# A change to a kernel

A Trainium2 kernel in raw Bass. Each change is traced through the code before it is run; then its result is given, and at the end why.

## The inputs

From the reference program:

~~~python
kernel_name = 'mk_sandwich_d1_jaxref_r4_da72ca'
_drawn_inputs = setup_inputs
def setup_inputs(seed: int=0):
    np.random.seed(seed)
    _w = jnp.asarray
    def _L0_attn_setup():
        import jax, jax.numpy as jnp
        import numpy as np
        DIM = 256
        DIM_HEAD = 64
        HEADS = DIM // DIM_HEAD
        B, N = (2, 512)
        LN_EPS = 1e-05
        RMS_EPS = 1e-08
        def _rmsnorm(x, gamma):
            d = x.shape[-1]
            norm = jnp.linalg.norm(x, axis=-1, keepdims=True) * d ** (-0.5)
            return x / jnp.maximum(norm, RMS_EPS) * gamma
        def _layernorm(x, gamma, beta):
            mu = jnp.mean(x, axis=-1, keepdims=True)
            var = jnp.var(x, axis=-1, keepdims=True)
            return (x - mu) * jax.lax.rsqrt(var + LN_EPS) * gamma + beta
        key = jax.random.key(seed)
        ks = jax.random.split(key, 8)
        s = DIM ** (-0.5)
        return {'x': jax.random.normal(ks[0], (B, N, DIM), dtype=jnp.float32), 'ln_gamma': jnp.ones((DIM,), jnp.float32), 'ln_beta': jnp.zeros((DIM,), jnp.float32), 'q_gamma': jnp.ones((DIM_HEAD,), jnp.float32), 'k_gamma': jnp.ones((DIM_HEAD,), jnp.float32), 'w_q': jax.random.normal(ks[1], (DIM, DIM), jnp.float32) * s, 'w_k': jax.random.normal(ks[2], (DIM, DIM), jnp.float32) * s, 'w_v': jax.random.normal(ks[3], (DIM, DIM), jnp.float32) * s, 'w_o': jax.random.normal(ks[4], (DIM, DIM), jnp.float32) * s, 'b_o': jnp.zeros((DIM,), jnp.float32)}
    _L0_attn_in = _L0_attn_setup()
    def _L0_ffn_setup():
        import jax, jax.numpy as jnp
        import numpy as np
        B, S, H, E = (2, 2048, 256, 8)
        SCALE = 0.5
        key = jax.random.key(seed)
        k1, k2 = jax.random.split(key)
        x = jax.random.normal(k1, (B, S, H), dtype=jnp.float32)
        gate_w = jax.random.normal(k2, (E, H), dtype=jnp.float32) * 0.02
        coeff = SCALE * (1.0 + 0.05 * jnp.arange(E, dtype=jnp.float32))
        expert_w = coeff[:, None, None] * jnp.eye(H, dtype=jnp.float32)
        return {'x': x, 'gate_w': gate_w, 'expert_w': expert_w}
    _L0_ffn_in = _L0_ffn_setup()
    _d = {'L0_attn_x': _L0_attn_in['x'], 'L0_attn_ln_gamma': _L0_attn_in['ln_gamma'], 'L0_attn_ln_beta': _L0_attn_in['ln_beta'], 'L0_attn_q_gamma': _L0_attn_in['q_gamma'], 'L0_attn_k_gamma': _L0_attn_in['k_gamma'], 'L0_attn_w_q': _L0_attn_in['w_q'], 'L0_attn_w_k': _L0_attn_in['w_k'], 'L0_attn_w_v': _L0_attn_in['w_v'], 'L0_attn_w_o': _L0_attn_in['w_o'], 'L0_attn_b_o': _L0_attn_in['b_o'], 'L0_ffn_gate_w': _L0_ffn_in['gate_w'], 'L0_ffn_expert_w': _L0_ffn_in['expert_w']}
    _x0 = _d['L0_attn_x']
    _d['L0_attn_x'] = jax.random.normal(jax.random.fold_in(jax.random.key(seed), 1), (2, 2048, 256), dtype=_x0.dtype)
    del _x0
    return _d
def setup_inputs(seed=0):
    import zlib
    import numpy as np
    out = dict(_drawn_inputs(seed))
    spreads = {'L0_attn_ln_gamma': (1.0, 0.2),
     'L0_attn_ln_beta': (0.0, 0.1),
     'L0_attn_q_gamma': (1.0, 0.2),
     'L0_attn_k_gamma': (1.0, 0.2),
     'L0_attn_b_o': (0.0, 0.1)}
    factors = {}
    for name, (base, spread) in spreads.items():
        noise = np.random.default_rng([zlib.crc32(name.encode()), seed]).standard_normal(out[name].shape)
        drawn = base * np.exp(spread * noise) if base else spread * noise
        out[name] = jnp.asarray(drawn.astype(out[name].dtype))
    for name, factor in factors.items():
        out[name] = (out[name] * factor).astype(out[name].dtype)
    return out
~~~

## The kernel

This version passes the check below. Parts that the changes do not touch are left out, as marked.

~~~python
import math
from contextlib import ExitStack
import concourse.bass as bass
from concourse import mybir
def build(nc, x, wqkvT, woT, weT, wgT, ln_gamma, ln_beta, q_gamma, k_gamma, b_o, out):
    f32, f32r, f16, u32 = mybir.dt.float32, mybir.dt.float32r, mybir.dt.float16, mybir.dt.uint32
    ALU, ACT, AX = mybir.AluOpType, mybir.ActivationFunctionType, mybir.AxisListType
    P = 128
    NB, N, D = x.shape
    DH = q_gamma.shape[0]
    H = D // DH
    KH = D // P
    NE = wgT.shape[1]
    NT = N // P
    TG = 4
    NG = NT // TG
    QB = 1024
    NQB = N // QB
    QT = QB // P
    BANK = 512
    STEPS = NQB * NT
    LAG = 3
    NEF, NEP = 2, 4
    VW = DH + 1 + DH
    VS = VW + 1
    XR = 4
    LN_EPS, RMS_EPS = 1e-5, 1e-8
# ... lines 28 to 31 left out
    with ExitStack() as ctx:
        def sb(name, shape, dt):
            return ctx.enter_context(nc.sbuf_tensor(name, shape, dt))
        def sem(name):
            return ctx.enter_context(nc.semaphore(name))
        x_all = sb("x_all", [P, NB * NT, D], f32)
        wqkv_h, wqkv_l = (sb(n, [P, KH, 3 * D], f32r) for n in ("wqkv_h", "wqkv_l"))
        wo_h, wo_l = (sb(n, [P, KH, D], f32r) for n in ("wo_h", "wo_l"))
        we_h, we_l = (sb(n, [P, KH, NE * D], f32r) for n in ("we_h", "we_l"))
        wg_h, wg_l = (sb(n, [P, KH, NE], f32r) for n in ("wg_h", "wg_l"))
        q_T = sb("q_T", [P, H * N], f16)
        k_T = sb("k_T", [P, 2, H * N], f16)
        v_mm = sb("v_mm", [P, NT * H, VS], f16)
        attn = sb("attn", [P, H * NQB * QT, DH], f32)
        lsum = sb("lsum", [P, H * NQB * QT], f32)
        e_f = sb("e_f", [P, NEF, QB], f32)
# ... lines 48 to 53 stand in the diff
        qk_n = e_f32[:, 1536:1536 + 2 * D]
        e_h32 = e_h[:, :, :].rearrange("p s n -> p (s n)")
# ... lines 56 to 66 stand in the diff
        part = sb("part", [P, 4], f32)
        st = sb("st", [P, TG, 6], f32)
        mv = sb("mv", [P, TG, 2], f32)
        var, sd, rs = (sb(n, [P, TG], f32) for n in ("var", "sd", "rs"))
        ss, nr, nm, rn = (sb(n, [P, 2 * H], f32) for n in ("ss", "nr", "nm", "rn"))
        rcol = sb("rcol", [P, 2 * H], f32)
        qn2 = sb("qn2", [P, NT, H], f32)
        qmx = sb("qmx", [P, H], f32)
# ... lines 75 to 89 stand in the diff
        ps_S = [bank(0, 2), bank(2, 2)]
        ps_O = bank(4, 4).rearrange("p (b c) -> p b c", c=BANK)[:, :, 0:2 * VW].rearrange(
            "p b (q c) -> p b q c", c=VW)
        ps_T = bank(0, 2).rearrange("p (k c) -> p k c", k=KH)
        ps_QK = [bank(2), bank(3)]
        ps_V = [bank(4)[:, 0:D], bank(5)[:, 0:D]]
        ps_TQ = bank(6).bitcast(f16)[:, 0:H * P]
# ... lines 97 to 103 stand in the diff
        raw_wqkv = raw_q[:, 0:KH * 3 * D].rearrange("p (k n) -> p k n", k=KH)
        raw_wo = raw_q[:, KH * 3 * D:KH * 4 * D].rearrange("p (k n) -> p k n", k=KH)
        raw_wg = sb("raw_wg", [P, KH, NE], f32)
# ... lines 107 to 131 stand in the diff
        out_d = out.rearrange("b (t p) d -> p (b t) d", p=P)
        def spread(ap, axis, n):
            ap = ap.unsqueeze(axis)
            shape = list(ap.shape)
            shape[axis] = n
            return ap.to_broadcast(shape)
        ACT_H = set(range(0, STEPS, 2))
        block = ctx.enter_context(nc.Block())
        @block.sync
        def _(sp):
            sp.dma_start(x_all[:, 0:TG, :], x_d[:, 0:TG, :]).then_inc(s_x, 16)
            sp.dma_start(raw_wqkv, wqkvT.rearrange("(k p) n -> p k n", p=P)).then_inc(s_wq, 16)
            sp.dma_start(raw_wo, woT.rearrange("(k p) n -> p k n", p=P)).then_inc(s_wq, 16)
            with sp.Fori(1, NB * NG) as g:
                wait(sp, s_x, g * 16)
# ... lines 147 to 153 stand in the diff
        @block.gpsimd
        def _(pool):
            start_at_one(pool, "pool")
            for m in (ident, ident16):
                pool.memset(m[:, :], 0.0).then_inc(s_id, 1)
            pool.memset(ones[:, :], 1.0).then_inc(s_ones, 1)
            for e in range(NE):
                pool.memset(rank[:, e:e + 1], float(NE - e)).then_inc(s_rank, 1)
            for i in range(2 * H):
                pool.memset(rcol[:, i:i + 1], 1.0 if i < H else 1.0 / KSCALE).then_inc(s_rank, 1)
            pool.memset(v_mm[:, :, DH:DH + 1], 1.0).then_inc(s_ones, 1)
            wait(pool, s_id, 2)
            for m in (ident, ident16):
# ... lines 167 to 181 stand in the diff
            for col, src in ((gam, ln_gamma), (bet, ln_beta)):
                for k in range(KH):
                    act.dma_start(col[:, k:k + 1], src[k * P:(k + 1) * P].rearrange("(p o) -> p o", o=1)).then_inc(s_small, 16)
            for dst, src in ((gam_row, ln_gamma), (bet_row, ln_beta), (bo_row, b_o), (qg_row, q_gamma), (kg_row, k_gamma)):
                act.dma_start(dst[:, :], src.partition_broadcast(P)).then_inc(s_small, 16)
# ... lines 187 to 189 left out
            act.activation(wqkv_h[:, :, :], raw_wqkv, ACT.Copy).then_inc(s_wh, 1)
            act.activation(wo_h[:, :, :], raw_wo, ACT.Copy).then_inc(s_wh, 1)
            wait(act, s_small, 160)
            act.activation(wg_h[:, :, :], raw_wg[:, :, :], ACT.Copy).then_inc(s_wh, 1)
            act.activation(xhat[:, 0:KH, :], raw_wqkv[:, :, 2 * D:3 * D], ACT.Square, accum_out=part[:, 0:1]).then_inc(s_prepA, 1)
            act.activation(sq[:, 0:D], gam_row[:, :], ACT.Square, accum_out=part[:, 1:2]).then_inc(s_prepA, 1)
            act.activation(sq[:, D:2 * D], bet_row[:, :], ACT.Square, accum_out=part[:, 2:3]).then_inc(s_prepA, 1)
            wait(act, s_we, 16)
            act.activation(we_h[:, :, :], raw_we, ACT.Copy).then_inc(s_wh, 1)
            wait(act, s_prep, 6)
            act.activation(tmp[7], tmp[6], ACT.Sqrt).then_inc(s_prepA, 1)
            def ln_root(g):
                wait(act, s_var, g + 1)
                act.activation(sd[:, :], var[:, :], ACT.Sqrt).then_inc(s_sd, 1)
# ... lines 204 to 225 left out
            with act.Fori(0, NB) as b:
# ... lines 227 to 237 left out
                act.activation(nm[:, 0:H], bank(0)[:, 0:H], ACT.Sqrt).then_inc(s_mx, 1)
                wait(act, s_nb, 2 * b + 2)
                def exp_step(hh, h, k):
                    s = hh * STEPS + k
                    wait(act, s_S, s + 1)
                    if not (isinstance(h, int) and k < NEF):
                        wait(act, s_El, s - NEF + 1)
                    act.activation(e_f[:, k % NEF, :], ps_S[k % 2], ACT.Exp, bias=bias_of(h), scale=CESC).then_inc(s_E, 1)
                    if k in ACT_H:
                        if not (isinstance(h, int) and k < NEP):
                            wait(act, s_PV, s - NEP + 1)
                        act.activation(e_h[:, k % NEP, :], ps_S[k % 2], ACT.Exp, bias=bias_of(h), scale=CESC).then_inc(s_EhA, 1)
                def low_out(unit):
                    wait(act, s_PV, unit * NT + NT)
                    wait(act, s_Oev, 2 * unit)
                    act.activation(ov_l[:, :, :].rearrange("p (b q) d -> p b q d", q=2), ps_O[:, :, :, DH + 1:],
                                   ACT.Copy).then_inc(s_OL, 1)
                def bias_of(h):
                    return nbias[:, h:h + 1] if isinstance(h, int) else nbias[:, bass.ds(h, 1)]
                def head_act(b, h):
                    hh = b * H + h
                    for k in range(STEPS):
                        exp_step(hh, h, k)
                        if k % NT == LAG - 1 and not (isinstance(h, int) and k < NT):
                            low_out(hh * NQB + k // NT - 1)
                head_act(b, 0)
# ... lines 264 to 288 stand in the diff
            wait(dve, s_prepP, 1)
            wait(dve, s_prepA, 3)
            dve.tensor_scalar(tmp[4], part[:, 1:2], float(D), None, ALU.mult).then_inc(s_prep, 1)
            wait(dve, s_prep, 1)
            dve.tensor_tensor(tmp[5], tmp[4], part[:, 2:3], ALU.add).then_inc(s_prep, 1)
            wait(dve, s_prep, 2)
            dve.tensor_scalar(tmp[8], bank(0)[:, 0:1], 2.0, None, ALU.mult).then_inc(s_prep, 1)
            wait(dve, s_prep, 3)
            dve.tensor_tensor(tmp[9], tmp[5], tmp[8], ALU.mult).then_inc(s_prep, 1)
# ... lines 298 to 300 left out
            dve.tensor_scalar(tmp[6], tmp[10], 2.0 ** -28, None, ALU.mult).then_inc(s_prep, 1)
            wait(dve, s_small, 160)
            dve.tensor_tensor(gq[:, :], qg_row[:, :], kg_row[:, :], ALU.mult).then_inc(s_prep, 1)
            wait(dve, s_prep, 7)
            dve.tensor_reduce(tmp[0], gq[:, :], AX.X, ALU.max, apply_absolute_value=True).then_inc(s_prep, 1)
            wait(dve, s_prep, 8)
            dve.tensor_scalar(tmp[1], tmp[0], 1e-30, 1.0 / QMAX, ALU.max, ALU.mult).then_inc(s_prep, 1)
            wait(dve, s_prep, 9)
            dve.reciprocal(tmp[2], tmp[1]).then_inc(s_prep, 1)
            wait(dve, s_prepA, 4)
            dve.reciprocal(tmp[11], tmp[7]).then_inc(s_prep, 1)
# ... lines 312 to 315 left out
            dve.reciprocal(CIV, CV).then_inc(s_prep, 1)
            dve.reciprocal(tmp[3], CQ).then_inc(s_prep, 1)
            wait(dve, s_prep, 15)
            dve.tensor_scalar(CESC, tmp[3], 1.0 / (KSCALE * math.sqrt(DH)), None, ALU.mult).then_inc(s_prep, 1)
# ... lines 320 to 325 left out
            def link(ins):
                ins.then_inc(s_dve, 1)
                chain[0] += 1
            def follow():
                wait(dve, s_dve, chain[1] + chain[0])
# ... lines 331 to 386 left out
            with dve.Fori(0, NB) as b:
# ... lines 388 to 400 left out
                dve.tensor_scalar(qmD[:, :], ident[0:H, 0:H], qmT[:, 0:1], None, ALU.mult).then_inc(s_mxD, 1)
                wait(dve, s_mx, b + 1)
                dve.tensor_scalar(nbias[:, :], nm[:, 0:H], CESC, None, ALU.mult).then_inc(s_nb, 1)
                wait(dve, s_nb, 2 * b + 1)
                dve.tensor_scalar(nbias[:, :], nbias[:, :], -KSCALE * math.sqrt(DH), TOP, ALU.mult, ALU.add).then_inc(s_nb, 1)
                def parts(hh, h, k):
# ... lines 407 to 409 left out
                    if k in ACT_H:
                        wait(dve, s_EhA, hh * len(ACT_H) + k // 2 + 1)
                    else:
                        wait(dve, s_E, s + 1)
                        dve.tensor_copy(e_h[:, k % NEP, :], e_f[:, k % NEF, :]).then_inc(s_EhD, 1)
                        wait(dve, s_EhD, hh * (STEPS - len(ACT_H)) + k // 2 + 1)
                    dve.tensor_tensor(e_l[:, k % NEP, :], e_f[:, k % NEF, :], e_h[:, k % NEP, :], ALU.subtract).then_inc(s_El, 1)
                def sum_out(unit, local):
                    wait(dve, s_OL, unit + 1)
                    a = attn[:, bass.ds(local * QT, QT), :] if not isinstance(local, int) else attn[:, local * QT:local * QT + QT, :]
                    lv = lsum[:, bass.ds(local * QT, QT)] if not isinstance(local, int) else lsum[:, local * QT:local * QT + QT]
                    dve.tensor_tensor(a.rearrange("p (b q) d -> p b q d", q=2), ps_O[:, :, :, 0:DH],
                                      ov_l[:, :, :].rearrange("p (b q) d -> p b q d", q=2), ALU.add).then_inc(s_Oev, 1)
                    dve.tensor_copy(lv.rearrange("p (b q) -> p b q", q=2), ps_O[:, :, :, DH]).then_inc(s_Oev, 1)
                def head_dve(b, h):
                    hh = b * H + h
                    for k in range(STEPS):
                        if k % NT == LAG - 1 and not (isinstance(h, int) and k < NT):
                            u = k // NT - 1
                            sum_out(hh * NQB + u, h * NQB + u)
                        parts(hh, h, k)
                head_dve(b, 0)
# ... lines 432 to 537 stand in the diff
            def split_mm(dst, terms, start=True):
                n = len(terms)
                for i, (l, r) in enumerate(terms):
                    ins = pe.matmul(dst, l, r, start=(i == 0), stop=(i == n - 1))
                return ins
            wait(pe, s_ones, 1)
            wait(pe, s_prepA, 1)
            pe.matmul(bank(0)[:, 0:1], ones[:, :], part[:, 0:1], start=True, stop=True).then_inc(s_prepP, 1)
            wait(pe, s_id, 4)
            wait(pe, s_prep, 3)
            wait(pe, s_ws, 1)
            def transpose_group(g, done):
                for k in range(KH):
# ... lines 551 to 561 stand in the diff
                wait(pe, s_vl, n - 1 if t else n)
                split_mm(ps_QK[t % 2], three(t, wqkv_h, wqkv_l, 0, 2 * D))
                split_mm(ps_V[t % 2], three(t, wqkv_h, wqkv_l, 2 * D, 3 * D)).then_inc(s_P, 1)
            def transpose_qk(g, t):
# ... lines 566 to 571 left out
                for h in range(H):
                    for a in range(2):
                        ins = pe.transpose(ps_TK[:, (2 * h + a) * P:(2 * h + a + 1) * P],
                                           qk_s[:, H + h, a * DH:(a + 2) * DH], ident16[:, :])
                ins.then_inc(s_T2, 1)
            with pe.Fori(0, NB) as b:
                with pe.Fori(0, NG) as gi:
                    g = b * NG + gi
                    wait(pe, s_xh, g * TG + TG)
                    wait(pe, s_y, KH * g)
# ... lines 582 to 589 left out
                pe.transpose(bank(0)[0:H, 0:P], qmx[:, :], ident[:, :]).then_inc(s_mxT, 1)
# ... lines 591 to 595 left out
                def scores(hh, h, k):
                    s = hh * STEPS + k
                    qb, j = k // NT, k % NT
                    first = isinstance(h, int)
# ... lines 600 to 604 left out
                    for a in range(2):
# ... lines 606 to 609 left out
                        for c in range(QB // BANK):
                            at = qb * QB + c * BANK
                            qt = q_T[:, h * N + at:h * N + at + BANK] if first else q_T[:, bass.ds(h * N + at, BANK)]
                            ins = pe.matmul(ps_S[k % 2][:, c * BANK:(c + 1) * BANK], kt, qt, start=(a == 0), stop=(a == 1),
                                            skip_group_check=True)
                    nc.disable_value_cache = True
                    ins.then_inc(s_S, 1)
                def pv(hh, h, k, unit):
# ... lines 618 to 620 left out
                    if j == 0:
                        wait(pe, s_Oev, 2 * unit)
                    at = j * H + h
# ... lines 624 to 626 left out
                    for q in range(QT):
                        for e, w in ((e_h, VW), (e_l, DH + 1)):
                            ins = pe.matmul(ps_O[:, q // 2, q % 2, 0:w], e[:, k % NEP, q * P:(q + 1) * P], v(w),
# ... lines 630 to 632 left out
                    ins.then_inc(s_PV, 1)
                def head_pe(b, h):
                    hh = b * H + h
                    for k in range(STEPS):
                        scores(hh, h, k)
                        if k >= LAG:
                            pv(hh, h, k - LAG, hh * NQB + (k - LAG) // NT)
                        elif not isinstance(h, int):
                            pv(hh - 1, h - 1, STEPS + k - LAG, hh * NQB - 1)
                head_pe(b, 0)
                with pe.Fori(1, H) as h:
                    head_pe(b, h)
# ... lines 645 to 672 stand in the diff
    from concourse.bass_utils import run_bass_kernel_spmd
    def get(name):
        return np.asarray(inputs[name])
    we = get("L0_ffn_expert_w")
    arrays = {
        "x": get("L0_attn_x"),
        "wqkvT": np.concatenate([get("L0_attn_w_" + n).T for n in "qkv"], axis=1),
        "woT": get("L0_attn_w_o").T,
# ... lines 681 to 695 left out
~~~

## The check

Each version is built for the chip and then run in the instruction-level simulator with its race detector on. The run must end, and the outputs must be finite and agree with the reference within bounds. A version can fail by a data race, a semaphore race, a deadlock, NaN or inf, wrong values, a read of memory that it has not written, or a refusal by the build. The simulator fills memory that was never written with NaN and refuses most reads of bytes that still belong to an earlier tile.

## Change 1, to the kernel above

~~~diff
--- before.py
+++ after.py
@@ -48,6 +48,7 @@
         e_h, e_l = (sb(n, [P, NEP, QB], f16) for n in ("e_h", "e_l"))
         ov_l = sb("ov_l", [P, QT, DH], f32)
         y_h, y_l = (sb(n, [P, KH, TG * P], f32r) for n in ("y_h", "y_l"))
+        n_h, n_l = (sb(n, [P, KH, TG * P], f32r) for n in ("n_h", "n_l"))
         e_f32 = e_f[:, :, :].rearrange("p s n -> p (s n)")
         y_f = e_f32[:, 0:KH * TG * P].rearrange("p (k n) -> p k n", k=KH)
         sq = e_f32[:, 1024:1024 + 2 * D]
@@ -56,11 +57,18 @@
         xhat = e_h32[:, 0:2 * TG * D].bitcast(f32).rearrange("p (t d) -> p t d", d=D)
         qk_s = e_h32[:, 2048:2048 + 6 * H * DH].rearrange("p (h c) -> p h c", h=2 * H)
         q_sq = e_h32[:, 3584:3584 + 2 * D].bitcast(f32)
+        k32 = k_T[:, :, :].rearrange("p a n -> p (a n)").bitcast(f32)
+        q32 = q_T[:, :].bitcast(f32)
+        xa = q32[:, 0:TG * D].rearrange("p (t d) -> p t d", d=D)
+        xn = q32[:, TG * D:2 * TG * D].rearrange("p (t d) -> p t d", d=D)
+        xe = k32[:, 0:NT * D].rearrange("p (t d) -> p t d", d=D)
+        f_b = k32[:, NT * D:(NT + 2) * D].rearrange("p (i d) -> p i d", d=D)
         ident = sb("ident", [P, P], f32)
         ident16 = sb("ident16", [P, P], f16)
         ones = sb("ones", [P, P], f32)
         gam, bet = (sb(n, [P, KH], f32) for n in ("gam", "bet"))
-        gam_row, bet_row, bo_row = (sb(n, [P, D], f32) for n in ("gam_row", "bet_row", "bo_row"))
+        gam_row, bet_row = (e_f32[:, i * D:(i + 1) * D] for i in range(2))
+        bo_row = sb("bo_row", [P, D], f32)
         qg_row, kg_row = (sb(n, [P, DH], f32) for n in ("qg_row", "kg_row"))
         gq = sb("gq", [P, DH], f32)
         c_ = sb("c_", [P, 24], f32)
@@ -75,15 +83,14 @@
         qmT = sb("qmT", [H, 1], f32)
         qmD = sb("qmD", [H, H], f32)
         nbias = sb("nbias", [P, H], f32)
-        rl = sb("rl", [P, H, TG], f32)
+        rl = sb("rl", [P, H, NT], f32)
         gs = sb("gs", [P, TG, NE], f32)
         gm = sb("gm", [P, TG], f32)
         hot = sb("hot", [P, TG, NE], f32)
         rank = sb("rank", [P, NE], f32)
-        st2 = sb("st2", [P, 6], f32)
-        mv2 = sb("mv2", [P, 2], f32)
-        sc2 = sb("sc2", [P, 4], f32)
-        f_a, f_b = (sb(n, [P, D], f32) for n in ("f_a", "f_b"))
+        st5 = sb("st5", [P, TG, 6], f32)
+        mv5 = sb("mv5", [P, TG, 2], f32)
+        var5, sd5, rs5 = (sb(n, [P, TG], f32) for n in ("var5", "sd5", "rs5"))
         banks = ctx.enter_context(nc.psum_tensor("banks", [P, 8 * BANK], f32))
         def bank(i, n=1):
             return banks[:, i * BANK:(i + n) * BANK]
@@ -97,7 +104,8 @@
         ps_TK = bank(7).bitcast(f16)[:, 0:2 * H * P]
         ps_X = [bank(2 + i) for i in range(XR)]
         ps_Y = [bank(6), bank(7)]
-        ps_G = bank(6)[:, 0:TG * NE]
+        ps_T3 = bank(6, 2).rearrange("p (k c) -> p k c", k=KH)
+        ps_G = bank(0)[:, 0:TG * NE]
         raw_we = k_T[:, :, :].rearrange("p a n -> p (a n)").bitcast(f32)[:, 0:KH * NE * D].rearrange(
             "p (k n) -> p k n", k=KH)
         raw_q = q_T[:, :].bitcast(f32)
@@ -107,25 +115,31 @@
         CQ, CESC, CV, CIV = (c_[:, i:i + 1] for i in range(4))
         tmp = [c_[:, i:i + 1] for i in range(4, 16)]
         owned = {}
-        def sems(owner, names):
+        def sems(owner, names, first=1):
             made = [sem("s_" + n) for n in names.split()]
-            owned.setdefault(owner, []).extend(made)
+            owned.setdefault(owner, []).extend((m, first) for m in made)
             return made
+        def start_of(s):
+            return next((first for group in owned.values() for m, first in group if m is s), 0)
         def wait(eng, s, value):
-            eng.wait_ge(s, value + any(s is m for group in owned.values() for m in group))
+            eng.wait_ge(s, value + start_of(s))
         def start_at_one(eng, owner):
-            for s in owned.get(owner, []):
-                eng.sem_inc(s, 1)
+            for s, first in owned.get(owner, []):
+                eng.sem_inc(s, first)
         s_x, s_small, s_wq, s_we, s_out = (sem("s_" + n) for n in "x small wq we out".split())
         s_id, s_rank, s_ones, s_qg, s_q2 = sems("pool", "id rank ones qg q2")
+        s_at, s_xa, s_fin = sems("pool", "at xa fin")
+        s_fs, = sems("pool", "fs", 2)
         s_prep, s_const, s_ws = sems("dve", "prep const ws")
         s_dve, s_var, s_xh, s_ys, s_ss, s_qkn, s_lo, s_vl, s_qe, s_qs, s_mxD, s_nb = sems(
             "dve", "dve var xh ys ss qkn lo vl qe qs mxD nb")
         s_held, = sems("dve", "held")
         s_EhD, s_El, s_Oev = sems("dve", "EhD El Oev")
-        s_c, s_at, s_al, s_var3, s_xn, s_nl, s_Xr, s_var5, s_fin = sems("dve", "c at al var3 xn nl Xr var5 fin")
+        s_c, s_rl, s_al, s_yb, s_var3, s_yn, s_xn, s_nl, s_Gr, s_c5, s_var5, s_f5 = sems(
+            "dve", "c rl al yb var3 yn xn nl Gr c5 var5 f5")
+        s_Xr, = sems("dve", "Xr", NE + 1)
         s_prepA, s_wh, s_sd, s_y, s_sq, s_vh, s_nr, s_hi, s_ke, s_mx = sems("act", "prepA wh sd y sq vh nr hi ke mx")
-        s_E, s_EhA, s_OL, s_ah, s_sd3, s_nh, s_sd5 = sems("act", "E EhA OL ah sd3 nh sd5")
+        s_E, s_EhA, s_OL, s_ah, s_sd3, s_nh, s_sd5, s_xc = sems("act", "E EhA OL ah sd3 nh sd5 xc")
         s_prepP, s_T, s_P, s_T2, s_mxT, s_mxB = sems("pe", "prepP T P T2 mxT mxB")
         s_S, s_PV, s_T3, s_Y, s_T4, s_G, s_X = sems("pe", "S PV T3 Y T4 G X")
         x_d = x.rearrange("b (t p) d -> p (b t) d", p=P)
@@ -147,7 +161,7 @@
                 sp.dma_start(x_all[:, bass.ds(g * TG, TG), :], x_d[:, bass.ds(g * TG, TG), :]).then_inc(s_x, 16)
             with sp.Fori(0, NB) as b:
                 with sp.Fori(0, NG) as g:
-                    wait(sp, s_fin, (b * NG + g) * TG + TG)
+                    wait(sp, s_fin, b * NG + g + 1)
                     sp.dma_start(out_d[:, bass.ds((b * NG + g) * TG, TG), :],
                                  x_all[:, bass.ds((b * NG + g) * TG, TG), :]).then_inc(s_out, 16)
             wait(sp, s_out, NB * NG * 16)
@@ -167,15 +181,59 @@
                 pool.affine_select(out=m[:, :], in_=m[:, :], compare_op=ALU.not_equal, fill=1.0, base=0,
                                    pattern=[[-1, P]], channel_multiplier=1).then_inc(s_id, 1)
             wait(pool, s_const, 1)
-            with pool.Fori(0, NB * NG) as g:
-                for t in range(TG):
-                    n = g * TG + t
-                    qv = qk_n[:, 0:D].rearrange("p (h d) -> p h d", h=H)
-                    wait(pool, s_qkn, n + 1)
-                    pool.tensor_tensor(qv, qv, spread(gq[:, :], 1, H), ALU.mult).then_inc(s_qg, 1)
-                    wait(pool, s_qg, n + 1)
-                    wait(pool, s_qs, n)
-                    pool.tensor_tensor(q_sq[:, :], qk_n[:, 0:D], qk_n[:, 0:D], ALU.mult).then_inc(s_q2, 1)
+            with pool.Fori(0, NB) as b:
+                with pool.Fori(0, NG) as gi:
+                    for t in range(TG):
+                        n = (b * NG + gi) * TG + t
+                        qv = qk_n[:, 0:D].rearrange("p (h d) -> p h d", h=H)
+                        wait(pool, s_qkn, n + 1)
+                        pool.tensor_tensor(qv, qv, spread(gq[:, :], 1, H), ALU.mult).then_inc(s_qg, 1)
+                        wait(pool, s_qg, n + 1)
+                        wait(pool, s_qs, n)
+                        pool.tensor_tensor(q_sq[:, :], qk_n[:, 0:D], qk_n[:, 0:D], ALU.mult).then_inc(s_q2, 1)
+                def normalise(gi):
+                    tiles = bass.ds(gi * TG, TG)
+                    wait(pool, s_T3, b * NG + gi)
+                    pool.tensor_tensor(xa.rearrange("p t (h d) -> p h t d", h=H),
+                                       attn[:, :, :].rearrange("p (h t) d -> p h t d", h=H)[:, :, tiles, :],
+                                       spread(rl[:, :, tiles], 3, DH), ALU.mult).then_inc(s_at, 1)
+                def residual(gi):
+                    g = b * NG + gi
+                    y = y_f[:, :, :].rearrange("p k (t d) -> p (k t) d", d=D)
+                    wait(pool, s_yn, g * TG + TG)
+                    xg = x_all[:, bass.ds(g * TG, TG), :]
+                    pool.tensor_tensor(xg, xg, y, ALU.add).then_inc(s_xa, 1)
+                def expert_sum(gi, t):
+                    n = (b * NG + gi) * TG + t
+                    xt = xe[:, bass.ds(gi * TG + t, 1), :].rearrange("p o d -> p (o d)")
+                    wait(pool, s_Xr, n * NE + NE)
+                    pool.tensor_tensor(xt, xt, f_b[:, t % 2, :], ALU.add).then_inc(s_fs, 1)
+                def finish(gi):
+                    g = b * NG + gi
+                    wait(pool, s_f5, g * TG + TG)
+                    xg = x_all[:, bass.ds(g * TG, TG), :]
+                    pool.tensor_tensor(xg, xg, xe[:, bass.ds(gi * TG, TG), :], ALU.add).then_inc(s_fin, 1)
+                def c_pool(gi, first=False, last=False):
+                    for t in range(TG):
+                        expert_sum(gi, t)
+                        if t == 1 and not last:
+                            residual(gi + 1)
+                        if t == 1 and not first:
+                            finish(gi - 1)
+                wait(pool, s_rl, 2 * b + 2)
+                wait(pool, s_Oev, 2 * (b * H * NQB + H * NQB))
+                wait(pool, s_S, (b * H + H) * STEPS)
+                normalise(0)
+                normalise(1)
+                residual(0)
+                c_pool(0, first=True)
+                normalise(2)
+                with pool.Fori(1, NG - 2) as gi:
+                    c_pool(gi)
+                    normalise(gi + 2)
+                c_pool(NG - 2)
+                c_pool(NG - 1, last=True)
+                finish(NG - 1)
         @block.scalar
         def _(act):
             start_at_one(act, "act")
@@ -264,25 +322,41 @@
                 with act.Fori(1, H) as h:
                     head_act(b, h)
                 low_out(b * H * NQB + H * NQB - 1)
-                def c_part(g, part_):
-                    if part_ == 0:
-                        wait(act, s_T3, g + 1)
-                        wait(act, s_X, g * TG * XR)
-                        act.activation(y_h[:, :, :], ps_T, ACT.Copy).then_inc(s_ah, 1)
-                    elif part_ == 2:
-                        wait(act, s_var3, 2 * g + 1)
-                        act.activation(sd[:, :], var[:, :], ACT.Sqrt).then_inc(s_sd3, 1)
-                        wait(act, s_var3, 2 * g + 2)
-                        act.activation(sd[:, :], var[:, :], ACT.Sqrt).then_inc(s_sd3, 1)
-                        wait(act, s_T4, g + 1)
-                        act.activation(y_h[:, :, :], ps_T, ACT.Copy).then_inc(s_nh, 1)
-                with act.Fori(0, NG) as gi:
+                def front_act(g):
+                    wait(act, s_T3, g + 1)
+                    wait(act, s_Y, 2 * g)
+                    act.activation(y_h[:, :, :], ps_T3, ACT.Copy).then_inc(s_ah, 1)
+                def root3(g, i):
+                    wait(act, s_var3, 2 * g + i + 1)
+                    act.activation(sd[:, :], var[:, :], ACT.Sqrt).then_inc(s_sd3, 1)
+                def high_n(g, gi):
+                    wait(act, s_xn, g * TG + TG)
+                    act.activation(xe[:, bass.ds(gi * TG, TG), :], xn, ACT.Copy).then_inc(s_xc, 1)
+                    wait(act, s_T4, g + 1)
+                    wait(act, s_X, g * TG * XR)
+                    act.activation(n_h[:, :, :], ps_T, ACT.Copy).then_inc(s_nh, 1)
+                def root5(g):
+                    wait(act, s_var5, g + 1)
+                    act.activation(sd5[:, :], var5[:, :], ACT.Sqrt).then_inc(s_sd5, 1)
+                def c_act(gi, first=False, last=False):
                     g = b * NG + gi
-                    for p_ in range(4):
-                        c_part(g, p_)
-                    for t in range(TG):
-                        wait(act, s_var5, g * TG + t + 1)
-                        act.activation(sc2[:, 1:2], sc2[:, 0:1], ACT.Sqrt).then_inc(s_sd5, 1)
+                    if not last:
+                        front_act(g + 1)
+                    if not first:
+                        root5(g - 1)
+                    if not last:
+                        root3(g + 1, 0)
+                        root3(g + 1, 1)
+                        high_n(g + 1, gi + 1)
+                front_act(b * NG)
+                root3(b * NG, 0)
+                root3(b * NG, 1)
+                high_n(b * NG, 0)
+                c_act(0, first=True)
+                with act.Fori(1, NG - 1) as gi:
+                    c_act(gi)
+                c_act(NG - 1, last=True)
+                root5(b * NG + NG - 1)
         @block.vector
         def _(dve):
             start_at_one(dve, "dve")
@@ -432,106 +506,172 @@
                 with dve.Fori(1, H) as h:
                     head_dve(b, h)
                 sum_out(b * H * NQB + H * NQB - 1, H * NQB - 1)
-                c_body = 4 + 2 * (2 * TG + 1) + TG + 1 + 6 + 5 * TG
-                with dve.Fori(0, NG) as gi:
-                    g = b * NG + gi
-                    cn = [0]
-                    def clink(ins):
-                        ins.then_inc(s_c, 1)
-                        cn[0] += 1
-                    def cfollow():
-                        wait(dve, s_c, g * c_body + cn[0])
-                    wait(dve, s_Oev, 2 * (b * H * NQB + H * NQB))
-                    clink(dve.reciprocal(rl[:, :, :], lsum[:, :].rearrange("p (h t) -> p h t", h=H)[:, :, bass.ds(gi * TG, TG)]))
-                    cfollow()
-                    clink(dve.tensor_scalar(rl[:, :, :], rl[:, :, :], CIV, None, ALU.mult))
-                    cfollow()
-                    dve.tensor_tensor(xhat[:, :, :].rearrange("p t (h d) -> p h t d", h=H),
-                                      attn[:, :, :].rearrange("p (h t) d -> p h t d", h=H)[:, :, bass.ds(gi * TG, TG), :],
-                                      spread(rl[:, :, :], 3, DH), ALU.mult).then_inc(s_at, 1)
+                wait(dve, s_Oev, 2 * (b * H * NQB + H * NQB))
+                dve.reciprocal(rl[:, :, :], lsum[:, :].rearrange("p (h t) -> p h t", h=H)).then_inc(s_rl, 1)
+                wait(dve, s_rl, 2 * b + 1)
+                dve.tensor_scalar(rl[:, :, :], rl[:, :, :], CIV, None, ALU.mult).then_inc(s_rl, 1)
+                class Chain:
+                    def __init__(self, s, per):
+                        self.s, self.per = s, per
+                    def begin(self, g):
+                        self.g, self.n = g, 0
+                    def link(self, ins):
+                        ins.then_inc(self.s, 1)
+                        self.n += 1
+                    def follow(self):
+                        wait(dve, self.s, self.g * self.per + self.n)
+                front = Chain(s_c, 2 * (2 * TG + 1))
+                last5 = Chain(s_c5, 2 * TG + 1)
+                y = y_f[:, :, :].rearrange("p k (t d) -> p (k t) d", d=D)
+                def x_tile(g, t):
+                    return x_all[:, bass.ds(g * TG + t, 1), :].rearrange("p o d -> p (o d)")
+                def xe_tile(gi, t):
+                    return xe[:, bass.ds(gi * TG + t, 1), :].rearrange("p o d -> p (o d)")
+                def low_attention(g):
                     wait(dve, s_ah, g + 1)
-                    dve.tensor_tensor(y_l[:, :, :], ps_T, y_h[:, :, :].bitcast(f32), ALU.subtract).then_inc(s_al, 1)
-                    y = y_f[:, :, :].rearrange("p k (t d) -> p (k t) d", d=D)
+                    dve.tensor_tensor(y_l[:, :, :], ps_T3, y_h[:, :, :].bitcast(f32), ALU.subtract).then_inc(s_al, 1)
+                def variances(src):
+                    for t in range(TG):
+                        front.link(dve.bn_stats(st[:, t, :], src(t)))
+                    front.follow()
+                    dve.sem_inc(s_held, 1)
+                    for t in range(TG):
+                        front.link(dve.bn_aggr(mv[:, t, :], st[:, t, :]))
+                    front.follow()
+                    dve.tensor_scalar(var[:, :], mv[:, :, 1], LN_EPS, None, ALU.add).then_inc(s_var3, 1)
+                def projected(g):
+                    front.begin(g)
+                    wait(dve, s_xa, g)
                     for i in range(2):
                         wait(dve, s_Y, 2 * g + i + 1)
-                        clink(dve.tensor_tensor(y[:, 2 * i:2 * i + 2, :], ps_Y[i].rearrange("p (t d) -> p t d", d=D),
-                                                spread(bo_row[:, :], 1, 2), ALU.add))
-                    cfollow()
-                    def cstats(src):
-                        for t in range(TG):
-                            clink(dve.bn_stats(st[:, t, :], src(t)))
-                        cfollow()
-                        dve.sem_inc(s_held, 1)
-                        for t in range(TG):
-                            clink(dve.bn_aggr(mv[:, t, :], st[:, t, :]))
-                        cfollow()
-                    xs = lambda t: x_all[:, bass.ds(g * TG + t, 1), :].rearrange("p o d -> p (o d)")
-                    cstats(lambda t: y[:, t, :])
-                    dve.tensor_scalar(var[:, :], mv[:, :, 1], LN_EPS, None, ALU.add).then_inc(s_var3, 1)
+                        dve.tensor_tensor(y[:, 2 * i:2 * i + 2, :], ps_Y[i].rearrange("p (t d) -> p t d", d=D),
+                                          spread(bo_row[:, :], 1, 2), ALU.add).then_inc(s_yb, 1)
+                    wait(dve, s_yb, 2 * g + 2)
+                    variances(lambda t: y[:, t, :])
+                def normal_y(g):
                     wait(dve, s_sd3, 2 * g + 1)
-                    clink(dve.reciprocal(rs[:, :], sd[:, :]))
-                    cfollow()
-                    for t in range(TG):
-                        clink(dve.tensor_scalar(y[:, t, :], y[:, t, :], mv[:, t, 0:1], rs[:, t:t + 1], ALU.subtract, ALU.mult))
-                    cfollow()
-                    xg = x_all[:, bass.ds(g * TG, TG), :]
-                    clink(dve.tensor_tensor(xg, xg, y, ALU.add))
-                    cfollow()
-                    cstats(xs)
-                    dve.tensor_scalar(var[:, :], mv[:, :, 1], LN_EPS, None, ALU.add).then_inc(s_var3, 1)
+                    front.link(dve.reciprocal(rs[:, :], sd[:, :]))
+                    front.follow()
+                    for t in range(TG):
+                        dve.tensor_scalar(y[:, t, :], y[:, t, :], mv[:, t, 0:1], rs[:, t:t + 1], ALU.subtract,
+                                          ALU.mult).then_inc(s_yn, 1)
+                def second_stats(g):
+                    wait(dve, s_xa, g + 1)
+                    wait(dve, s_yn, g * TG + TG)
+                    variances(lambda t: x_tile(g, t))
+                def normal_x(g):
                     wait(dve, s_sd3, 2 * g + 2)
-                    clink(dve.reciprocal(rs[:, :], sd[:, :]))
-                    cfollow()
-                    for t in range(TG):
-                        dve.tensor_scalar(xhat[:, t, :], xs(t), mv[:, t, 0:1], rs[:, t:t + 1], ALU.subtract, ALU.mult).then_inc(s_xn, 1)
+                    front.link(dve.reciprocal(rs[:, :], sd[:, :]))
+                    front.follow()
+                    wait(dve, s_T4, g)
+                    wait(dve, s_xc, g)
+                    for t in range(TG):
+                        dve.tensor_scalar(xn[:, t, :], x_tile(g, t), mv[:, t, 0:1], rs[:, t:t + 1], ALU.subtract,
+                                          ALU.mult).then_inc(s_xn, 1)
+                def low_n(g):
                     wait(dve, s_nh, g + 1)
-                    dve.tensor_tensor(y_l[:, :, :], ps_T, y_h[:, :, :].bitcast(f32), ALU.subtract).then_inc(s_nl, 1)
-                    wait(dve, s_G, g + 1)
-                    clink(dve.tensor_copy(gs[:, :, :], ps_G.rearrange("p (t e) -> p t e", e=NE)))
-                    cfollow()
-                    clink(dve.tensor_reduce(gm[:, :], gs[:, :, :], AX.X, ALU.max))
-                    cfollow()
+                    dve.tensor_tensor(n_l[:, :, :], ps_T, n_h[:, :, :].bitcast(f32), ALU.subtract).then_inc(s_nl, 1)
+                GATE = 6
+                def choose(g):
+                    own = Chain(s_Gr, GATE)
+                    own.begin(g)
                     bc = lambda a: spread(a, 2, NE)
                     rk = spread(rank[:, :], 1, TG)
-                    clink(dve.tensor_tensor(hot[:, :, :], gs[:, :, :], bc(gm[:, :]), ALU.is_equal))
-                    cfollow()
-                    clink(dve.tensor_tensor(hot[:, :, :], hot[:, :, :], rk, ALU.mult))
-                    cfollow()
-                    clink(dve.tensor_reduce(gm[:, :], hot[:, :, :], AX.X, ALU.max))
-                    cfollow()
-                    clink(dve.tensor_tensor(hot[:, :, :], rk, bc(gm[:, :]), ALU.is_equal))
-                    cfollow()
-                    for t in range(TG):
-                        m = (g * TG + t) * NE
-                        for e in range(NE):
-                            if e % 2 == 0:
-                                wait(dve, s_X, (g * TG + t) * XR + e // 2 + 1)
-                            if e >= 2:
-                                wait(dve, s_Xr, m + e - 1)
-                            a = (f_a, f_b)[e % 2]
-                            src, w = ps_X[e // 2][:, (e % 2) * D:(e % 2) * D + D], hot[:, t, e:e + 1]
-                            if e == 1:
-                                wait(dve, s_fin, g * TG + t)
-                                dve.tensor_scalar(a[:, :], src, w, None, ALU.mult).then_inc(s_Xr, 1)
-                            else:
-                                dve.scalar_tensor_tensor(out=a[:, :], in0=src, scalar=w, in1=xhat[:, t, :] if e == 0 else a[:, :],
-                                                         op0=ALU.mult, op1=ALU.add).then_inc(s_Xr, 1)
-                        wait(dve, s_Xr, m + NE)
-                        clink(dve.tensor_tensor(f_a[:, :], f_a[:, :], f_b[:, :], ALU.add))
-                        cfollow()
-                        clink(dve.bn_stats(st2[:, :], f_a[:, :]))
-                        cfollow()
-                        dve.sem_inc(s_held, 1)
-                        clink(dve.bn_aggr(mv2[:, :], st2[:, :]))
-                        cfollow()
-                        dve.tensor_scalar(sc2[:, 0:1], mv2[:, 1:2], LN_EPS, None, ALU.add).then_inc(s_var5, 1)
-                        wait(dve, s_sd5, g * TG + t + 1)
-                        clink(dve.reciprocal(sc2[:, 2:3], sc2[:, 1:2]))
-                        cfollow()
-                        clink(dve.tensor_scalar(f_b[:, :], f_a[:, :], mv2[:, 0:1], sc2[:, 2:3], ALU.subtract, ALU.mult))
-                        cfollow()
-                        dve.tensor_tensor(xs(t), xs(t), f_b[:, :], ALU.add).then_inc(s_fin, 1)
-                    assert cn[0] == c_body, (cn[0], c_body)
+                    wait(dve, s_G, g + 1)
+                    wait(dve, s_Xr, g * TG * NE)
+                    own.link(dve.tensor_copy(gs[:, :, :], ps_G.rearrange("p (t e) -> p t e", e=NE)))
+                    own.follow()
+                    own.link(dve.tensor_reduce(gm[:, :], gs[:, :, :], AX.X, ALU.max))
+                    own.follow()
+                    own.link(dve.tensor_tensor(hot[:, :, :], gs[:, :, :], bc(gm[:, :]), ALU.is_equal))
+                    own.follow()
+                    own.link(dve.tensor_tensor(hot[:, :, :], hot[:, :, :], rk, ALU.mult))
+                    own.follow()
+                    own.link(dve.tensor_reduce(gm[:, :], hot[:, :, :], AX.X, ALU.max))
+                    own.follow()
+                    own.link(dve.tensor_tensor(hot[:, :, :], rk, bc(gm[:, :]), ALU.is_equal))
+                    own.follow()
+                    assert own.n == GATE
+                def select(g, gi, t):
+                    m = (g * TG + t) * NE
+                    if t == 0:
+                        wait(dve, s_xc, g + 1)
+                    for e in range(NE):
+                        if e % 2 == 0:
+                            wait(dve, s_X, (g * TG + t) * XR + e // 2 + 1)
+                        if e >= 2:
+                            wait(dve, s_Xr, m + e - 1)
+                        src, w = ps_X[e // 2][:, (e % 2) * D:(e % 2) * D + D], hot[:, t, e:e + 1]
+                        fb = f_b[:, t % 2, :]
+                        if e == 1:
+                            wait(dve, s_fs, g * TG + t - 1)
+                            dve.tensor_scalar(fb, src, w, None, ALU.mult).then_inc(s_Xr, 1)
+                        else:
+                            a = xe_tile(gi, t) if e % 2 == 0 else fb
+                            dve.scalar_tensor_tensor(out=a, in0=src, scalar=w, in1=a, op0=ALU.mult,
+                                                     op1=ALU.add).then_inc(s_Xr, 1)
+                def sum_stats(g, gi, t):
+                    wait(dve, s_fs, g * TG + t + 1)
+                    if t == 0:
+                        last5.begin(g)
+                    last5.link(dve.bn_stats(st5[:, t, :], xe_tile(gi, t)))
+                def sum_variances(g):
+                    last5.follow()
+                    dve.sem_inc(s_held, 1)
+                    for t in range(TG):
+                        last5.link(dve.bn_aggr(mv5[:, t, :], st5[:, t, :]))
+                    last5.follow()
+                    dve.tensor_scalar(var5[:, :], mv5[:, :, 1], LN_EPS, None, ALU.add).then_inc(s_var5, 1)
+                def normal_sum(g, gi):
+                    wait(dve, s_sd5, g + 1)
+                    last5.link(dve.reciprocal(rs5[:, :], sd5[:, :]))
+                    last5.follow()
+                    for t in range(TG):
+                        dve.tensor_scalar(xe_tile(gi, t), xe_tile(gi, t), mv5[:, t, 0:1], rs5[:, t:t + 1], ALU.subtract,
+                                          ALU.mult).then_inc(s_f5, 1)
+                def c_dve(gi, first=False, last=False):
+                    g = b * NG + gi
+                    if not last:
+                        low_attention(g + 1)
+                    choose(g)
+                    select(g, gi, 0)
+                    if not first:
+                        last5.begin(g - 1)
+                        last5.n = TG - 1
+                        sum_stats(g - 1, gi - 1, TG - 1)
+                        sum_variances(g - 1)
+                    if not last:
+                        projected(g + 1)
+                    select(g, gi, 1)
+                    if not first:
+                        normal_sum(g - 1, gi - 1)
+                    if not last:
+                        normal_y(g + 1)
+                    sum_stats(g, gi, 0)
+                    select(g, gi, 2)
+                    if not last:
+                        second_stats(g + 1)
+                    sum_stats(g, gi, 1)
+                    if not last:
+                        normal_x(g + 1)
+                    select(g, gi, 3)
+                    sum_stats(g, gi, 2)
+                    if not last:
+                        low_n(g + 1)
+                g0 = b * NG
+                low_attention(g0)
+                projected(g0)
+                normal_y(g0)
+                second_stats(g0)
+                normal_x(g0)
+                low_n(g0)
+                c_dve(0, first=True)
+                with dve.Fori(1, NG - 1) as gi:
+                    c_dve(gi)
+                c_dve(NG - 1, last=True)
+                sum_stats(g0 + NG - 1, NG - 1, TG - 1)
+                sum_variances(g0 + NG - 1)
+                normal_sum(g0 + NG - 1, NG - 1)
         @block.tensor
         def _(pe):
             start_at_one(pe, "pe")
@@ -551,11 +691,9 @@
                     for t in range(TG):
                         ins = pe.transpose(ps_T[:, k, t * P:(t + 1) * P], xhat[:, t, k * P:(k + 1) * P], ident[:, :])
                 ins.then_inc(done, 1)
-            def three(t, w_h, w_l, c0, c1):
+            def three(t, w_h, w_l, c0, c1, a_h=y_h, a_l=y_l):
                 tok = slice(t * P, (t + 1) * P)
-                return ([(y_h[:, k, tok], w_h[:, k, c0:c1]) for k in range(KH)]
-                        + [(y_l[:, k, tok], w_h[:, k, c0:c1]) for k in range(KH)]
-                        + [(y_h[:, k, tok], w_l[:, k, c0:c1]) for k in range(KH)])
+                return [(a[:, k, tok], w[:, k, c0:c1]) for a, w in ((a_h, w_h), (a_l, w_h), (a_h, w_l)) for k in range(KH)]
             def project(g, t):
                 n = g * TG + t
                 wait(pe, s_qkn, n - 1 if t else n)
@@ -645,28 +783,57 @@
                 for k in range(STEPS - LAG, STEPS):
                     pv(b * H + H - 1, H - 1, k, b * H * NQB + H * NQB - 1)
                 wait(pe, s_ws, 4)
-                with pe.Fori(0, NG) as gi:
-                    g = b * NG + gi
+                def attention_T(g):
                     wait(pe, s_at, g + 1)
-                    wait(pe, s_E, (b * H + H) * STEPS)
-                    wait(pe, s_Oev, 2 * (b * H * NQB + H * NQB))
-                    transpose_group(g, s_T3)
+                    wait(pe, s_yb, 2 * g)
+                    for k in range(KH):
+                        for t in range(TG):
+                            ins = pe.transpose(ps_T3[:, k, t * P:(t + 1) * P],
+                                               xa[:, t, k * P:(k + 1) * P], ident[:, :])
+                    ins.then_inc(s_T3, 1)
+                def project_attention(g):
                     wait(pe, s_al, g + 1)
                     for i in range(2):
                         for t in range(2 * i, 2 * i + 2):
                             ins = split_mm(ps_Y[i][:, (t % 2) * D:(t % 2 + 1) * D], three(t, wo_h, wo_l, 0, D))
                         ins.then_inc(s_Y, 1)
+                def norm_T(g):
                     wait(pe, s_xn, g * TG + TG)
-                    transpose_group(g, s_T4)
+                    wait(pe, s_Gr, g * 6)
+                    for k in range(KH):
+                        for t in range(TG):
+                            ins = pe.transpose(ps_T[:, k, t * P:(t + 1) * P],
+                                               xn[:, t, k * P:(k + 1) * P], ident[:, :])
+                    ins.then_inc(s_T4, 1)
+                def gate(g):
                     wait(pe, s_nl, g + 1)
                     for t in range(TG):
-                        ins = split_mm(ps_G[:, t * NE:(t + 1) * NE], three(t, wg_h, wg_l, 0, NE))
+                        ins = split_mm(ps_G[:, t * NE:(t + 1) * NE], three(t, wg_h, wg_l, 0, NE, n_h, n_l))
                     ins.then_inc(s_G, 1)
-                    for t in range(TG):
-                        for c in range(XR):
-                            if t:
-                                wait(pe, s_Xr, (g * TG + t - 1) * NE + 2 * c + 2)
-                            split_mm(ps_X[c], three(t, we_h, we_l, c * BANK, (c + 1) * BANK)).then_inc(s_X, 1)
+                def experts(g, t):
+                    for c in range(XR):
+                        wait(pe, s_Xr, (g * TG + t) * NE - NE + 2 * c + 2)
+                        split_mm(ps_X[c], three(t, we_h, we_l, c * BANK, (c + 1) * BANK, n_h, n_l)).then_inc(s_X, 1)
+                def c_pe(gi, last=False):
+                    g = b * NG + gi
+                    if not last:
+                        attention_T(g + 1)
+                    gate(g)
+                    experts(g, 0)
+                    if not last:
+                        project_attention(g + 1)
+                    for t in range(1, TG):
+                        experts(g, t)
+                    if not last:
+                        norm_T(g + 1)
+                wait(pe, s_E, (b * H + H) * STEPS)
+                wait(pe, s_Oev, 2 * (b * H * NQB + H * NQB))
+                attention_T(b * NG)
+                project_attention(b * NG)
+                norm_T(b * NG)
+                with pe.Fori(0, NG - 1) as gi:
+                    c_pe(gi)
+                c_pe(NG - 1, last=True)
 def kernel(**inputs):
     import numpy as np
     import concourse.bacc as bacc
~~~

### Trace

1. Hunks in order.
- Buffers: `n_h, n_l` added; `xa, xn` overlaid on `q_T`; `xe, f_b` on `k_T`; `gam_row, bet_row` on `e_f32[:, 0:512]`; `rl` widened; `st5, mv5, var5, sd5, rs5` replace `st2, mv2, sc2, f_a`.
- PSUM: `ps_T3` on banks 6-7 (shared with `ps_Y`); `ps_G` moves to bank 0 (shared with `ps_T`).
- Semaphores: per-semaphore start values (`s_fs` 2, `s_Xr` 9); `s_at`, `s_fin` go to pool; `s_xa, s_fs, s_rl, s_yb, s_yn, s_Gr, s_c5, s_f5, s_xc` are new.
- sync waits once per group. Pool gains normalise, residual, expert_sum, finish. Act, dve and pe get a pipeline overlapping group g+1's front with group g's experts.

2. Space, bytes per partition. x_all 32768, wqkv 12288, wo 4096, we 32768, wg 128, q_T 16384, k_T 32768, v_mm 64·130·2 = 16640, attn 16384, lsum 256, e_f 8192, e_h/e_l 16384, ov_l 2048, y 8192, n 8192: 207488. Identities and ones add 1280; gam/bet, bo, qg/kg, gq and c_ add 1904; part to qmx add 624; qmT to raw_wg add 836. The total is 212132. The Trainium skill's SBUF page gives 224 KiB less 16 KiB scratch, about 208 KiB. Slack is about 700; rounding every tensor to 32 bytes costs about 250. It fits narrowly.

3. Overlay extents. `q32` has 4096 floats: xa 0:1024, xn 1024:2048. `k32` has 8192: xe 0:4096, f_b 4096:4608. All in bounds.

4. `gam_row` and `bet_row`: written by DMA under `s_small`; act waits 160 (ten DMAs, four column loads, five rows and one more) before its Square reads. `sq` is 1024:1536, so there is no overlap. Any later `y_f` write comes from act, which first waits `s_T`, raised by pe behind dve's `s_xh`, or from dve, which waits `s_prepA` 3 in prep. Closed.

5. Can xa overwrite q_T while scores read it? Pool waits `s_S, (b*H + H)*STEPS`, every score matmul of the batch, and `s_Oev`. xn and xe come later through at, T3, yn, xa and xn, so they inherit that order. `rl` is guarded by `wait(pool, s_rl, 2 * b + 2)`.

6. Start values. First expert waits: n=0, c=0 asks -8+2+9 = 3; c=3 asks -8+8+9 = 9. The one `sem_inc(s, 9)` meets all of them. `s_fs` at n=0 asks -1+2 = 1, with start 2. Each of these semaphores has one incrementing engine. The intermediate constant is negative but the final one is not.

7. PSUM banks 6-7. `attention_T(g)` waits `s_yb, 2 * g`, so dve has read both `ps_Y` of g-1. `project_attention(g)` waits `s_al, g + 1`; dve's subtract follows act's copy through `s_ah`. Entry from attention waits `s_Oev` and `s_E`; the last step, 31, is odd, so act's last e_h exponent precedes its last `s_E`. Closed.

8. Bank 0. `gate(g)` waits `s_nl, g + 1`, after act and dve read `ps_T`. `norm_T(g)` waits `s_Gr, g * 6`, after `choose(g-1)` copied `ps_G`. Gate columns are finished groups one after another, so a `start` clearing bits does not hurt an open sum. Closed.

9. ps_X. `experts(g,t)` bank c waits count (n-1)·8+2c+2, the previous tile's odd read of that bank. `select` waits `s_X` n·4+e//2+1. Closed.

10. Operand buffers. `front_act(g)` rewrites y_h after `s_Y, 2 * g`. `high_n(g)` rewrites n_h after `s_X, g*TG*XR`, every expert matmul of earlier groups; gate precedes those on pe. n_l follows `s_nh`. xn is rewritten after `s_T4, g` and `s_xc, g`. xa is rewritten after `s_T3`. `y` is rewritten after `s_xa, g`. Closed.

11. f_b and xe. Tile n's e=1 waits `s_fs` n-1, which is the pool sum of tile n-2, same parity slot. xe is filled by act's copy of xn; dve waits `s_xc, g + 1` at t=0. Pool adds at `s_Xr` n·8+8. dve's bn_stats waits `s_fs` n+1; finish waits all four `s_f5`. Closed.

12. Chain counts. front: 4+4+1 twice = 18 = 2*(2*TG+1). last5: 4+4+1 = 9. In the loop `last5.begin(g-1)`, n=3, stats make 4, wait (g-1)·9+4; aggregates 8; reciprocal 9; only then does `sum_stats(g, gi, 0)` begin g. After the last trip n is 3 for g0+3, which the final `sum_stats` continues. choose has six links and a final follow, so `hot` is written before select; its first link waits `s_Xr, g*TG*NE` for the earlier readers.

13. Deadlock, first trip. Pool normalises 0 and 1 (`s_T3` 1), then residual 0 needs `s_yn` 4; dve reaches that through low_attention and projected. `low_attention(1)` needs `attention_T(1)`: `s_at` 2 and `s_yb` 2 are met. select 0, then `projected(1)` needs `project_attention(1)`, issued after `experts(0,0)`. Pool sums tiles 0 and 1, then residual 1 needs `s_yn` 8, which dve's `normal_y(1)` gives before select 2. `second_stats(1)` needs `s_xa` 2. `low_n(1)` needs `norm_T(1)` after tile 3's experts, whose reads dve has done. No cycle.

14. Middle trip gi=1: normalise(2) ran after pool's tile 3. act order `front_act(2)`, `root5(0)`, `root3(2)` matches dve's `sum_variances(0)`, `projected(2)`. Pool's residual 2 precedes finish 0; both `normal_sum(0)` and `normal_y(2)` come before dve's next pool wait. Last trip: normalise(3) was done in gi=1; `root5(2)`, finish 2, then the tails of group 3. No cycle.

15. Batch 1 rewriting k_T and q_T. Pool's batch-1 `s_qg` comes after `finish(NG-1)` on its queue; the Trainium skill says a Pool instruction completes when all eight cores are done, and each core goes in order, so that count covers finish. The waits of `transpose_qk` on the q values are in left-out lines; its q operand, in `qk_s`, is split from the product Pool makes in `qv`.

16. Operands. Pool's new instructions read only SBUF. select has one PSUM input. The strided `xa` view has three free dims. `bass.ds` is given Python integers in first and last calls; nothing printed forbids that.

17. Numerics: even experts add onto the xn copy, odd ones to f_b, then the sum: same terms as before.

18. The riskiest access is xe over k_T with f_b's two slots, closed by the `s_S` wait and `s_fs` n-1. Remaining doubt is the narrow space and the left-out phase lines. The forecast is a pass.

Verdict before the run: it passes the check (chance of passing: 83 in 100).

### Result

The version passed the check.

## Why change 1 passed

A near version failed with a data race:

~~~text
RaceCondition: Single-core race (core 0)
READ(lsum) without proper synchronization with prior op WRITE(lsum) which is DVE instruction #426, but this READ is only synchronized with DVE instructions through #424.
Prior Instruction I-5431 : DVE TensorCopy out=[dt.float32@lsum_set+56:[[64, 128], [1, 8]]] in=[dt.float32@banks_set+2112:[[4096, 128], [512, 4], [129, 2]]]  update:S[s_Oev]++1
Current Instruction I-5432 : DVE Reciprocal out=[dt.float32@rl_set:[[64, 128], [1, 64]]] in=[dt.float32@lsum_set:[[64, 128], [1, 64]]]  update:S[s_rl]++1
~~~

From that version to this one (the hunks that bear on the fault; 8 others are left out):

~~~diff
--- before.py
+++ after.py
@@ -512,4 +507,5 @@
                     head_dve(b, h)
                 sum_out(b * H * NQB + H * NQB - 1, H * NQB - 1)
+                wait(dve, s_Oev, 2 * (b * H * NQB + H * NQB))
                 dve.reciprocal(rl[:, :, :], lsum[:, :].rearrange("p (h t) -> p h t", h=H)).then_inc(s_rl, 1)
                 wait(dve, s_rl, 2 * b + 1)
~~~

The place that the near version broke is Vector's batched read of `lsum`. `sum_out` for the last head ends with `dve.tensor_copy(lv..., ps_O[:, :, :, DH]).then_inc(s_Oev, 1)`, and the next compute instruction is `dve.reciprocal(rl...)` over all of `lsum`. Program order on one engine does not settle it: the Trainium skill's VectorE page says the pipeline drain does not make a same-engine read after write safe.

The passing code puts `wait(dve, s_Oev, 2 * (b * H * NQB + H * NQB))` between them. Each unit adds two increments, so batch 0 waits for 2·8 = 16, plus the start value 1. That includes the copy, the second increment of the eighth unit. The old kernel had this wait inside its group loop; the change moved the reciprocal out, and the wait had to move with it.

The near version lacks that line. Its message names the pair: the copy into `lsum_set+56`, eight columns, which is the last unit (local 7, 7·8 = 56), and the Reciprocal of all 64 columns, synchronized only through #424 when the write is #426. The rule that decides is the message's; the skill page agrees. The overlays and the shared banks rest on other waits, those traced for `xe`, `xn`, `f_b` and the banks. The pass does not settle the chip: not run there.

The trace in hindsight. The forecast was right. Step 15 does not name Vector's reads of `xe`: `sum_stats` and `normal_sum` read `xe` after they or an earlier Vector instruction waited for `s_fs`, so `s_fs` does not show that those reads are done; `s_f5`, which Pool's `finish` waits for, does.

The verdict rested on steps 7 to 14, which close the bank, operand and ring waits. The line the near version tests was not closed: step 5 took `s_Oev` for Pool and `rl` for its reader, but did not ask who orders Vector's `lsum` copy before its own reciprocal. That is a gap, not a wrong statement.

Recounted: front 2·9 = 18, last5 9, space 212132 of about 212,800 with about 700 left before the rounding. The result settles the space doubt for the build. Step 4's tenth DMA ("one more") and its later `y_f` writers, and step 15's batch-1 order, rested on left-out lines; the simulator found no fault there.

To carry over. When a Vector read is hoisted out of a loop to sit right after the Vector instruction that writes its input, check that the completion wait moved with it and that its count includes the last write.
